# A change to a kernel

A Trainium2 kernel in Tile. Each change is traced through the code before it is run; then its result is given, and at the end why.

## The inputs

From the reference program:

~~~python
kernel_name = 'mk_gnn_preln_d1_gnn_r8_e6f850'
def setup_inputs(seed: int=0):
    np.random.seed(seed)
    _w = jnp.asarray
    def _rec_inputs():
        import jax
        import jax.numpy as jnp
        _gk = jax.random.key(seed)
        x = -0.000202 + 1 * jax.random.normal(jax.random.fold_in(_gk, 1), (12500, 128), jnp.float32)
        _s = jax.random.randint(jax.random.fold_in(_gk, 2), (200000,), 0, 12500, jnp.int32)
        _d = jax.random.randint(jax.random.fold_in(_gk, 3), (200000,), 0, 12500, jnp.int32)
        _loop = jnp.arange(12500, dtype=jnp.int32)
        src = jnp.concatenate([_s, _d, _loop])
        dst = jnp.concatenate([_d, _s, _loop])
        _o = jnp.argsort(dst, stable=True)
        src = src[_o]
        dst = dst[_o]
        edge_attr_20 = -8.62073e-06 + 0.999901 * jax.random.normal(jax.random.fold_in(_gk, 12), (412500, 20), jnp.float32)
        edge_weight = jax.random.uniform(jax.random.fold_in(_gk, 13), (412500,), jnp.float32, 0.0, 0.999999)
        return (x, src, dst, edge_attr_20, edge_weight)
    x, src, dst, edge_attr_20, edge_weight = _rec_inputs()
    def _L0_gnn_setup():
        import jax, jax.numpy as jnp
        import numpy as np
        N_ATOMS = 6250
        N_EDGES = 200000
        N_ATOM_BASIS = 128
        N_RBF = 20
        N_FILTERS = 128
        LOG2 = 0.6931471805599453
        def ssp(x):
            return jax.nn.softplus(x) - LOG2
        key = jax.random.key(seed)
        ks = jax.random.split(key, 16)
        x = jax.random.normal(ks[0], (N_ATOMS, N_ATOM_BASIS), dtype=jnp.float32)
        f_ij = jax.random.normal(ks[1], (N_EDGES, N_RBF), dtype=jnp.float32)
        rcut_ij = jax.random.uniform(ks[2], (N_EDGES,), dtype=jnp.float32)
        idx_i = jnp.sort(jax.random.randint(ks[3], (N_EDGES,), 0, N_ATOMS))
        idx_j = jax.random.randint(ks[4], (N_EDGES,), 0, N_ATOMS)
        s = lambda fi: 1.0 / np.sqrt(fi)
        W_in2f = jax.random.normal(ks[5], (N_ATOM_BASIS, N_FILTERS), dtype=jnp.float32) * s(N_ATOM_BASIS)
        W_f1 = jax.random.normal(ks[6], (N_RBF, N_FILTERS), dtype=jnp.float32) * s(N_RBF)
        b_f1 = jnp.zeros((N_FILTERS,), dtype=jnp.float32)
        W_f2 = jax.random.normal(ks[7], (N_FILTERS, N_FILTERS), dtype=jnp.float32) * s(N_FILTERS)
        b_f2 = jnp.zeros((N_FILTERS,), dtype=jnp.float32)
        W_o1 = jax.random.normal(ks[8], (N_FILTERS, N_ATOM_BASIS), dtype=jnp.float32) * s(N_FILTERS)
        b_o1 = jnp.zeros((N_ATOM_BASIS,), dtype=jnp.float32)
        W_o2 = jax.random.normal(ks[9], (N_ATOM_BASIS, N_ATOM_BASIS), dtype=jnp.float32) * s(N_ATOM_BASIS)
        b_o2 = jnp.zeros((N_ATOM_BASIS,), dtype=jnp.float32)
        return {'x': x, 'f_ij': f_ij, 'rcut_ij': rcut_ij, 'idx_i': idx_i, 'idx_j': idx_j, 'W_in2f': W_in2f, 'W_f1': W_f1, 'b_f1': b_f1, 'W_f2': W_f2, 'b_f2': b_f2, 'W_o1': W_o1, 'b_o1': b_o1, 'W_o2': W_o2, 'b_o2': b_o2}
    _L0_gnn_all = _L0_gnn_setup()
    _L0_gnn_in = {k: v for k, v in _L0_gnn_all.items() if k in ('W_in2f', 'W_f1', 'b_f1', 'W_f2', 'b_f2', 'W_o1', 'b_o1', 'W_o2', 'b_o2')}
    del _L0_gnn_all
    return {'x': x, 'src': src, 'dst': dst, 'edge_attr_20': edge_attr_20, 'edge_weight': edge_weight, 'L0_gnn_W_in2f': _L0_gnn_in['W_in2f'], 'L0_gnn_W_f1': _L0_gnn_in['W_f1'], 'L0_gnn_b_f1': _L0_gnn_in['b_f1'], 'L0_gnn_W_f2': _L0_gnn_in['W_f2'], 'L0_gnn_b_f2': _L0_gnn_in['b_f2'], 'L0_gnn_W_o1': _L0_gnn_in['W_o1'], 'L0_gnn_b_o1': _L0_gnn_in['b_o1'], 'L0_gnn_W_o2': _L0_gnn_in['W_o2'], 'L0_gnn_b_o2': _L0_gnn_in['b_o2']}
~~~

## The kernel

This version passes the check below. Parts that the changes do not touch are left out, as marked.

~~~python
import itertools
import math
from contextlib import ExitStack
import concourse.bass as bass
import concourse.tile as tile
from concourse import mybir
from concourse.ap import dram_disjoint_views
from concourse._compat import with_exitstack
F32 = mybir.dt.float32
BF16 = mybir.dt.bfloat16
F16 = mybir.dt.float16
I32 = mybir.dt.int32
AF = mybir.ActivationFunctionType
ALU = mybir.AluOpType
PSUM = bass.MemoryType.PSUM
P = 128
TG = 16
CH = 512
NCHUNK = TG * P // CH
QT = CH // P
SEGS = (61, 59, 44, 23, 14, 8)
RW = P + 1
# ... lines 23 to 25 left out
ZR = 8
ZN = 2
WR = 32
# ... lines 29 to 42 left out
NEAR = 2 * P
def ceil_div(a, b):
    return -(-a // b)
def sequence(n_edges):
# ... lines 47 to 50 left out
    for g in range(n):
        for _ in range(NCHUNK):
            w = WIN if g in permuted else CH
            off.append(min(e, n_edges))
            size.append(max(0, min(w, n_edges - e)))
# ... lines 56 to 58 left out
def gnn_kernel(
    ctx: ExitStack,
    tc: tile.TileContext,
    x: bass.AP,
    src_t: bass.AP,
    dst_t: bass.AP,
    dst_c: bass.AP,
    rcut_t: bass.AP,
    f_t: bass.AP,
    src_n: bass.AP,
    rcut_n: bass.AP,
    f_n: bass.AP,
    p_f: bass.AP,
    p_i: bass.AP,
    w_in2f: bass.AP,
    w_f1: bass.AP,
    b_f1: bass.AP,
    w_f2: bass.AP,
    b_f2: bass.AP,
    w_o1: bass.AP,
    b_o1: bass.AP,
    w_o2: bass.AP,
    b_o2: bass.AP,
    out: bass.AP,
    n_edges: int,
):
    nc = tc.nc
    N, D = x.shape
    NGA, _, RBF, _ = f_t.shape
# ... lines 88 to 90 left out
    assert D == P and src_n.shape == (P, NT) and max(SETS) * NCHUNK <= P
    NTILE = ceil_div(N, P)
    SUMT = ceil_div(N + P, P)
    parts = next(n for n in range(3, SUMT + 1) if SUMT % n == 0)
    NCH = sum(n > 0 for n in size)
    ends_at = [sum(SEGS[:i + 1]) for i in range(len(SEGS))]
    steps, g = [], 0
    while g < NG:
# ... lines 99 to 104 left out
        if w:
            n = NCHUNK // 2 * w
            beside = sum(own[1:], [])
# ... lines 108 to 113 left out
    place_of = {s: k for k, s in enumerate(steps)}
# ... lines 115 to 117 left out
    NBLK = NTILE
# ... lines 119 to 122 left out
    ROOM = [DEEP * NBLK if d > 1 else FIXED for d in DEPTH]
    assert DEEP == 4 and DEEP * NBLK - FIXED <= ZR
    assert sum(SEGS) == NG
    off = off + [n_edges]
    class Segment:
        def __init__(self, k):
            self.g0 = sum(SEGS[:k])
# ... lines 130 to 137 left out
            ended = [i for i in range(len(SETS)) if permuted[sum(SETS[:i + 1]) - 1] in here]
            assert len(ended) < 2 and sum(SETS) == NPG
# ... lines 140 to 143 left out
            plain = (self.c1 - self.c0 - self.nw) * CH
            apart = 1 - (own[1] - own[0]) / (plain + self.nw * WIN)
            def mean(fixed, width=P):
# ... lines 147 to 151 left out
                return (plain * apart * width / N + self.nw * over) / QT
# ... lines 153 to 158 left out
            self.rows = self.row(NBLK) + P // 2
            self.all = self.rows + self.nw * P
            self.table = tc.dram_tile([self.all, RW], F32, name=f"slots{k}")
            self.views = dram_disjoint_views(self.table[:, :], VIEWS + 1)
# ... lines 163 to 186 left out
    QN = QT * P
    NQ = ceil_div(N, QN)
    NC = NG * NCHUNK
    NPART = ceil_div(NC, P)
    NX = 14
    WP = 3 * WR
    tables = [(0, QN)]
    for q in range(NQ):
        start = max(0, q * QN - NEAR)
        tables.append((start, (q + 1) * QN + NEAR + P - start))
    table_of = []
    for c in range(NC):
        n = off[c] * N // n_edges
        table_of.append(0 if n < QN - NEAR - P else min(n // QN, NQ - 1) + 1)
    ident = sbuf("ident", [P, P])
    eps = sbuf("eps", [P, 1])
    half = sbuf("half", [P, 1])
    win, wf1, wf2, wo1, wo2 = (sbuf(n, [P, P]) for n in ("win", "wf1", "wf2", "wo1", "wo2"))
    bf1, bo1 = (sbuf(n, [P, 1]) for n in ("bf1", "bo1"))
# ... lines 206 to 211 left out
    after = sbuf("after", [P, P], F16)
# ... lines 213 to 216 left out
    zero = sbuf("zero", [P, ZR * RW])
    bad = sbuf("bad", [1, NFLAG])
    w1s = sbuf("w1s", [3 * WR, 3, P], BF16)
    slots_of = sbuf("slots_of", [P, CH], F16)
    every = sbuf("every", [P, P], F16)
    most_over = sbuf("most_over", [P, TG])
    dump = sbuf("dump", [P, QT])
    h3 = tc.dram_tile([NTILE * P, 3 * P], BF16, name="h3")
    h3_t = [tc.dram_tile([r, 3 * P], BF16, name=f"h3_{i}") for i, (_, r) in enumerate(tables)]
    rel_d = tc.dram_tile([NC, CH], BF16, name="rel_d")
    sums = tc.dram_tile([SUMT * P, P], F32, name="sums")
    segs = [Segment(k) for k in range(len(SEGS))]
    sorts = [s for s in segs if s.nw]
    sels, lifts = {}, {}
    for s in sorts:
        if s.T not in sels:
            sels[s.T] = sbuf(f"sel{s.T}", [3 * WR, QT, 4], BF16)
            lifts[s.T] = sbuf(f"lift{s.T}", [P, QT])
    fix = [tc.dram_tile([n * NCHUNK * ROOM[i], RW], F32, name=f"fix{i}")
           for i, n in enumerate(SETS)]
    fix_of = [(i, w) for i, n in enumerate(SETS) for w in range(n * NCHUNK)]
    ln = ctx.enter_context(tc.tile_pool(name="ln", bufs=2))
    state = ctx.enter_context(tc.tile_pool(name="state", bufs=1))
    early_room = state.tile([P, NTILE * P], F32, name="early_room", tag="agg")
# ... lines 241 to 245 left out
    heads = [slice(0, FIRST), slice(FIRST, NC)]
    shifts = [sbuf(f"shift{i}", [1, h.stop - h.start], I32) for i, h in enumerate(heads)]
# ... lines 248 to 250 left out
    base, last_w, strays, kept_in = (early_row(k) for k in range(1, 5))
    def load_x(q):
        n = min(QT, NTILE - q * QT)
        full = min(n, N // P - q * QT)
        xb = ln.tile([P, QT, P], F32, name="xb")
        if full < n:
            nc.vector.memset(xb[:, full:n, :], 0.0)
            nc.sync.dma_start(xb[:N % P, full, :], x[q * QN + full * P:N, :])
        if full:
            nc.sync.dma_start(xb[:, :full, :], x[q * QN:q * QN + full * P, :]
# ... lines 261 to 265 left out
    def bounds(i, engine):
        h = heads[i]
        c0 = h.start
        while c0 < h.stop:
            t = table_of[c0]
            c1 = next((c for c in range(c0, h.stop) if table_of[c] != t), h.stop)
            engine.memset(base[:, c0:c1], float(tables[t][0]))
            engine.memset(last_w[:, c0:c1], float(tables[t][1] - WR))
            c0 = c1
            yield
    def shift(i):
        h = heads[i]
        nc.vector.tensor_sub(strays[:, h], first[:, h], base[:, h])
        nc.vector.tensor_scalar(kept_in[:, h], strays[:, h], 0.0, None, op0=ALU.max)
        nc.vector.tensor_tensor(kept_in[:, h], kept_in[:, h], last_w[:, h], op=ALU.min)
        nc.vector.tensor_copy(shifts[i], kept_in[:, h])
        nc.vector.tensor_tensor(strays[:, h], strays[:, h], kept_in[:, h], op=ALU.not_equal)
        nc.vector.tensor_reduce(bad[:, NFLAG - 1 - i:NFLAG - i], strays[:, h],
                                axis=mybir.AxisListType.X, op=ALU.max)
    def part_load(k):
        c0, n = parts_c[k]
        nc.sync.dma_start(dc[k][:n, :], dst_c[c0:c0 + n, :])
    def relative(k):
        n = parts_c[k][1]
        d0 = ln.tile([P, 1], F32, name="d0")
# ... lines 291 to 295 left out
    def ranges(psum):
        ends = ln.tile([P, 2, NPART], F32, name="ends", bufs=1)
        for i, op in enumerate((ALU.max, ALU.min)):
            for k in range(NPART):
                nc.vector.tensor_reduce(ends[:, i, k:k + 1], rel[:, k, :],
                                        axis=mybir.AxisListType.X, op=op)
                yield
        nc.vector.tensor_scalar(ends[:, 0, :], ends[:, 0, :], float(WR), None, op0=ALU.is_ge)
        nc.vector.tensor_scalar(ends[:, 1, :], ends[:, 1, :], 0.0, None, op0=ALU.is_lt)
        while quads:
            yield
# ... lines 307 to 311 left out
    def constants():
# ... lines 313 to 316 left out
        for j in range(NCHUNK):
            nc.sync.dma_start(wf1[32 * j:32 * j + RBF, :], w_f1)
# ... lines 319 to 322 left out
        for _ in bounds(0, nc.gpsimd):
            pass
        nc.gpsimd.memset(zero, 0.0)
# ... lines 326 to 343 left out
        nc.vector.scalar_tensor_tensor(after, ident, BIG, after, op0=ALU.mult, op1=ALU.add)
# ... lines 345 to 347 left out
    def permute_constants():
# ... lines 349 to 353 left out
        yield
        for q in range(3):
            rows = slice(WR * q, WR * q + RBF)
            w = ln.tile([P, P], F32, name="w_left", bufs=1)[rows, :]
            nc.vector.tensor_copy(w1s[rows, 0, :], wf1[rows, :])
            nc.vector.tensor_sub(w, wf1[rows, :], w1s[rows, 0, :])
            nc.vector.tensor_copy(w1s[rows, 1, :], w)
            nc.vector.tensor_sub(w, w, w1s[rows, 1, :])
            nc.vector.tensor_copy(w1s[rows, 2, :], w)
            yield
        nc.vector.tensor_add(every, after, rest_of)
        for t in range(QT):
            nc.vector.tensor_scalar(dump[:, t:t + 1], spare, float(sorts[0].rows - N + t * P), None,
                                    op0=ALU.add)
        at = ln.tile([P, 1], F32, name="row_at", bufs=1)
        at_i = ln.tile([P, 1], I32, name="row_at_i", bufs=1)
        nc.vector.tensor_scalar(at, spare, -float(N), None, op0=ALU.add)
        nc.vector.tensor_copy(at_i, at)
        nc.vector.tensor_scalar(at_i, at_i, WR - 1, None, op0=ALU.bitwise_and)
        nc.vector.tensor_copy(at, at_i)
        yield
        ind = ln.tile([P, 5], F32, name="ind", bufs=1)
        nc.vector.tensor_scalar(ind, places[:, RBF:RBF + 5], at, None, op0=ALU.is_equal)
        for T in sels:
            edge_t = T * P
            half_t = edge_t / 2
            for t, (e0, e1, c) in enumerate(((1.0, 0.0, -edge_t), (0.5, 0.5, -half_t - 1.0),
# ... lines 381 to 383 left out
                nc.vector.tensor_copy(sels[T][:, t, 0:3], ind[:3 * WR, 0:3])
# ... lines 385 to 388 left out
                nc.vector.scalar_tensor_tensor(sels[T][:, t, 3:4], ind[:3 * WR, 4:5], e1 * P,
                                               w[:3 * WR, 0:1], op0=ALU.mult, op1=ALU.add)
                yield
# ... lines 392 to 403 left out
    def make_h(q, psum, halves=False):
        n = min(QT, NTILE - q * QT)
        xb = early.pop(q, None)
        if xb is None:
            xb = load_x(q)
            for _ in range(6 if halves else 3):
                yield
# ... lines 411 to 415 left out
        if halves:
            yield
# ... lines 418 to 420 left out
        yield
# ... lines 422 to 431 left out
        yield
        if halves:
            yield
# ... lines 435 to 437 left out
        if halves:
            yield
        xT = ln.tile([P, QT, P], F32, name="xT")
        nc.scalar.activation(xT[:, :n, :], xps[:, :n, :], AF.Relu)
        yield
# ... lines 443 to 445 left out
        if halves:
            yield
        left = ln.tile([P, QT, P], F32, name="left")
        nc.scalar.activation(left[:, :n, :], hps[:, :n, :], AF.Copy)
        hb = ln.tile([P, QT, 3, P], BF16, name="hb")
        nc.scalar.activation(hb[:, :n, 0, :], left[:, :n, :], AF.Copy)
        yield
        nc.vector.tensor_sub(left[:, :n, :], left[:, :n, :], hb[:, :n, 0, :])
        if halves:
            yield
        nc.scalar.activation(hb[:, :n, 1, :], left[:, :n, :], AF.Copy)
        yield
        nc.vector.tensor_sub(hb[:, :n, 2, :], left[:, :n, :], hb[:, :n, 1, :])
        for (b, rows), table in zip(tables, h3_t):
            lo = max(0, b - q * QN) // P
            hi = min(n, (b + rows - q * QN) // P)
            if lo < hi:
                r = q * QN + lo * P - b
                nc.sync.dma_start(
                    table[r:r + (hi - lo) * P, :].rearrange("(c p) f -> p c f", p=P),
                    hb[:, lo:hi, :, :].rearrange("p c k f -> p c (k f)"))
                if b + rows == QN:
                    yield
            if q == NQ - 1:
                for r in range(NTILE * P - b, rows, P):
                    if r >= 0:
                        nc.sync.dma_start(table[r:r + P, :],
                                          zero[:, :3 * P // 2].bitcast(BF16))
        nc.sync.dma_start(
            h3[q * QN:q * QN + n * P, :].rearrange("(c p) f -> p c f", p=P),
            hb[:, :n, :, :].rearrange("p c k f -> p c (k f)"))
        yield
    def softplus_parts(a, r, z, bias):
        nc.scalar.activation(a, z, AF.Abs, bias=bias)
        nc.scalar.activation(r, z, AF.Relu, bias=bias)
    def softplus_end(a, r):
        softplus_logs(a)
        nc.vector.tensor_add(r, r, a)
    def softplus_logs(a):
        nc.scalar.activation(a, a, AF.Exp, scale=-1.0)
        nc.scalar.activation(a, a, AF.Ln, bias=half, scale=0.5)
    def x_pieces(t0, n):
# ... lines 488 to 491 left out
        if full:
            pieces.append((P, slice(0, full), slice(n0, n0 + full * P)))
        if rest:
            pieces.append((rest, slice(full, n), slice(n0 + full * P, N)))
        return pieces
    def x_load(xo, pieces):
        for p, cs, rows in pieces:
            nc.sync.dma_start(xo[:p, cs, :], x[rows, :].rearrange("(c p) f -> p c f", p=p))
    def x_bias(xo, pieces):
        for p, cs, rows in pieces:
            xi = xo[:p, cs, :]
            nc.vector.tensor_add(xi, xi, spread(bo2[:p, :], xi.shape[1]))
    def finish(t0, n, sT, quad, psum, z, xs=None, q=0, bank=("v", 3)):
# ... lines 505 to 518 left out
        yield
        nc.vector.scalar_tensor_tensor(r_n, z, nbo1, r_n, op0=ALU.max, op1=ALU.add)
        yield
        if not laid:
            v = psum.tile([P, QT, P], F32, name="v_out", tag=bank[0], bufs=bank[1])
        for i in range(n):
            nc.tensor.matmul(v[:, i, :], r_n[:, i * P:(i + 1) * P], wo2, start=not laid, stop=True,
                             skip_group_check=laid)
        yield
        if xs is not None:
            xo = xs[q]
        for p, cs, rows in pieces:
            xi = xo[:p, cs, :]
            nc.vector.tensor_add(xi, xi, v[:p, cs, :])
        yield
        for p, cs, rows in pieces:
            nc.sync.dma_start(out[rows, :].rearrange("(c p) f -> p c f", p=p), xo[:p, cs, :])
    def anyway(edge, quad, psum):
        before = edge.tile([P, P], F32, name="before", bufs=1)
        nc.vector.tensor_scalar(before, places, float(N), spare, op0=ALU.add, op1=ALU.is_lt)
        none = edge.tile([P, SUMT // parts * P], F32, name="none", bufs=1)
        nc.vector.memset(none, 0.0)
        rows = sums[:, :].rearrange("(p a c) f -> a p (c f)", p=P, a=parts)
        for a in range(parts):
            nc.sync.dma_start(rows[a], none)
        with tc.For_i(0, NGA, 1) as g:
            f = edge.tile([P, CH], F32, name="f")
            for j in range(NCHUNK):
                nc.sync.dma_start(f[32 * j:32 * j + RBF, :],
                                  f_t[bass.ds(g, 1), j].rearrange("b k n -> k (b n)"))
            ends = []
            for name, t in (("src", src_t), ("dst", dst_t)):
                e = edge.tile([P, TG], I32, name=name)
                nc.sync.dma_start(e, t[:, bass.ds(g * TG, TG)])
                ends.append(e)
            rcut = edge.tile([P, TG], F32, name="rcut")
            nc.sync.dma_start(rcut, rcut_t[:, bass.ds(g * TG, TG)])
# ... lines 556 to 559 left out
            for c in range(NCHUNK):
                z = psum.tile([P, 2, CH], F32, name="z")[:, 0, :]
                nc.tensor.matmul(z, wf1[32 * c:32 * c + RBF, :], f[32 * c:32 * c + RBF, :],
# ... lines 563 to 567 left out
            row = edge.tile([P, TG], I32, name="row")
            for t in range(TG):
# ... lines 570 to 572 left out
                same = quad.tile([P, P], F32, name="same")
# ... lines 574 to 578 left out
                                               accum_out=count[:, t:t + 1])
                one = slice(t, t + 1)
                nc.vector.tensor_scalar(other[:, one], src[:, one], -1.0, spare,
                                        op0=ALU.mult, op1=ALU.add)
                nc.vector.scalar_tensor_tensor(other[:, one], count[:, one], 0.0, other[:, one],
                                               op0=ALU.is_gt, op1=ALU.mult)
                nc.vector.tensor_add(row[:, one], other[:, one], src[:, one])
                near = quad.tile([P, 3, P], BF16, name="near")
                nc.gpsimd.indirect_dma_start(
                    out=near.rearrange("p k f -> p (k f)"), out_offset=None, in_=h3[:, :],
                    in_offset=bass.IndirectOffsetOnAxis(ap=ends[1][:, one], axis=0))
                v = psum.tile([P, P], F32, name="v", bufs=3)
                nc.tensor.matmul(v, r[:, c, i * P:(i + 1) * P], wf2, start=True, stop=True)
                hg = quad.tile([P, P], F32, name="hg")
                nc.vector.tensor_add(hg, near[:, 1, :], near[:, 2, :])
                nc.vector.tensor_add(hg, hg, near[:, 0, :])
                m = quad.tile([P, P], F32, name="m")
                nc.vector.tensor_add(m, v, bf2)
                nc.vector.tensor_mul(m, m, hg)
# ... lines 598 to 601 left out
                nc.gpsimd.indirect_dma_start(
                    out=sums[:, :], out_offset=bass.IndirectOffsetOnAxis(ap=row[:, one], axis=0),
                    in_=o, in_offset=None, compute_op=ALU.add)
        for t0 in range(0, NTILE, QT):
            n = min(QT, NTILE - t0)
# ... lines 607 to 614 left out
            for _ in finish(t0, n, sT[:, :n, :].rearrange("p c f -> p (c f)"), quad, psum, z):
# ... lines 616 to 618 left out
    ) as quad, tc.tile_pool(name="psum", bufs=1, space=PSUM) as psum, tc.tile_pool(name="state_ps", bufs=1, space=PSUM) as state_ps:
# ... lines 620 to 626 left out
        bank = state_ps.tile([P, CH], F32, name="count_ps")
        count_ps, room_ps = bank[:, :P // 2].bitcast(F16), bank[:, P // 2:]
        def clear(seg):
            todo = []
            def put(b, e, low):
# ... lines 632 to 634 left out
                for q in range(0, 2 * (e - b), P):
                    n = min(P, 2 * (e - b) - q)
                    for r in range(low, half - low, ZN * ZR):
                        w = min(ZN * ZR, half - low - r)
                        todo.append((
                            v[q:q + n, r * RW:(r + w) * RW].rearrange("r (k f) -> r k f", f=ZR * RW),
                            zero[:n, None, :].to_broadcast([n, w // ZR, ZR * RW]),
                            int(b != seg.b0)))
            full = (NBLK - 1) // BG * BG
            for b, e in ((0, seg.b0), (seg.b0, min(seg.b1, full)), (seg.b1, full)):
                if b < e:
                    put(b, e, seg.low)
            for b in range(full, NBLK):
# ... lines 648 to 650 left out
                for r in range(2):
                    r0 = seg.row(b) + r * half + low
                    todo.append((seg.views[VIEWS][r0:r0 + n * ZR, :]
                                 .rearrange("(q c) f -> q (c f)", c=ZR), zero[:n, :], 1))
# ... lines 655 to 657 left out
        def behind(put, name):
            tc.add_manual_dep(put.ins, name,
                              mybir.DependencyInfo(mybir.DependencyClass.Sync,
                                                   mybir.DependencyReason.DATA),
                              reason="order of scatters")
        def paced(put, k, i, n):
            if k < 2:
                return
            for event, ahead in PACE.get(i, ()) if n > 1 or i else PACE.get(1, PACE.get(0, ())):
                name = behind_of.get((event, min(k + ahead, NCH - 1)))
                if name:
                    behind(put, name)
        class Group:
            by_part = False
            def __init__(self, g):
# ... lines 673 to 675 left out
                if g not in permuted:
                    j = g - sum(p < g for p in permuted)
                    if j % NB == 0:
                        kept["f"] = edge.tile([P, NB, CH], F32, name="f")
                        n = min(NB, NG - NPG - j)
                        nc.sync.dma_start(kept["f"][:, :n, :],
                                          f_n[j:j + n].rearrange("b k n -> k b n"))
# ... lines 683 to 687 left out
                if i == cuts[b]:
                    w = (min(self.seg.g0 + cuts[b + 1], ceil_div(self.seg.c1, NCHUNK)) - g) * TG
                    cols = slice(g * TG, g * TG + w)
# ... lines 691 to 696 left out
                self.at = slice((i - cuts[b]) * TG, (i - cuts[b] + 1) * TG)
# ... lines 698 to 706 left out
                self.near = {}
                self.out = {}
            def rows(self, c):
                k = self.g * NCHUNK + c
                t = table_of[k]
                i = int(k >= FIRST)
                at = k - heads[i].start
                if self.by_part:
                    self.near[c] = edge.tile([P, 3 * P], BF16, name="near_p", bufs=4)[WP:, :]
                else:
                    self.near[c] = edge.tile([WP, P], BF16, name="near", bufs=8)
                start = nc.sync.value_load(shifts[i][0:1, at:at + 1], min_val=0,
                                           max_val=tables[t][1] - WR)
                rows = h3_t[t][bass.ds(start, WR), :]
                if self.by_part:
                    nc.sync.dma_start(self.near[c], rows)
                else:
                    nc.sync.dma_start(self.near[c], rows.rearrange("r (k f) -> (r k) f", f=P))
            def columns(self):
                if len(self.cols) == 3:
                    w, src_i, _ = self.cols
                    part = edge.tile([P, SB * TG], I32, name="part", bufs=1)
                    nc.vector.tensor_scalar(part[:, :w], src_i[:, :w], 7, None,
                                            op0=ALU.logical_shift_right)
                    blk = edge.tile([P, SB * TG], F32, name="blk")
                    nc.vector.tensor_copy(blk[:, :w], part[:, :w])
                    nc.vector.tensor_scalar(src_i[:, :w], src_i[:, :w], P - 1, None,
# ... lines 734 to 755 left out
                                                (seg.T + 1) * P / 2 + half, op0=ALU.mult,
                                                op1=ALU.add)
                    nc.vector.tensor_scalar(start_t[:, :, 3], row_t[:, 1, :, 3],
                                            seg.T * P + P / 2 + BIG - 1.0, None, op0=ALU.add)
                    self.cols += [blk, place, start]
                self.rcut, self.blk, self.place, self.start = (t[:, self.at] for t in self.cols[2:])
            def hidden(self, c):
                z = psum.tile([P, 2, CH], F32, name="z")
                for k in range(2):
                    rows = slice(32 * (c + k), 32 * (c + k) + RBF)
                    nc.tensor.matmul(z[:, k, :], wf1[rows, :], self.f[rows, :],
                                     start=True, stop=True)
                self.pair[c] = z
            def hidden_exp(self, c):
                z = self.pair[c]
                i = (self.g * NCHUNK + c) // 2
                r = quad.tile([P, 2, CH], F32, name="r", bufs=RB)
                nc.scalar.activation(r, z, AF.Exp, bias=bf1, accum_out=exps[:, i:i + 1])
                self.pair[c] = r
            def hidden_log(self, c):
                r = self.pair[c]
# ... lines 777 to 784 left out
            def rank(self, c):
# ... lines 786 to 792 left out
                for i, at in enumerate(seg.cleared):
                    if k != at or k == seg.c0:
# ... lines 795 to 803 left out
                nc.tensor.matmul(free, after, self.inb[c], start=k == seg.c0, stop=False,
                                 skip_group_check=True)
                kept["inb"] = self.inb[c]
            def rank_end(self, c):
# ... lines 808 to 823 left out
                if c == self.n - 1 or self.g == 0 or place_of[self.g, c + 1] > place_of[self.g, c] + 1:
                    w = slice(self.found * QT, (c + 1) * QT)
# ... lines 826 to 831 left out
            def pass_on(self):
                nc.tensor.matmul(free, rest_of, kept["inb"], start=False, stop=False,
                                 skip_group_check=True)
# ... lines 835 to 843 left out
            def window(self, c):
                if c == 0 or self.g == 0:
                    at = self.rel[:, c:c + 1 if self.g == 0 else NCHUNK, :]
                    nc.vector.tensor_scalar(at, at, prow[:WP, :], None, op0=ALU.is_equal)
                self.at_w = self.rel[:, c, :]
            def bias(self, c):
                v = psum.tile([P, QT, P], F32, name="v", bufs=3)
                if self.g * NCHUNK + c < 1:
                    nc.tensor.matmul(v.rearrange("p t f -> p (t f)"),
                                     ones[0:1, :].to_broadcast([1, P]), spread(bf2[0:1, :], QT),
                                     start=True, stop=False, skip_group_check=True)
# ... lines 855 to 857 left out
            def value(self, c, v):
                r = self.pair[c // 2 * 2][:, c % 2, :]
                for i in range(QT):
                    done = nc.tensor.matmul(v[:, i, :], r[:, i * P:(i + 1) * P], wf2,
                                     start=False, stop=True, skip_group_check=True)
                behind_of["value", place_of[self.g, c]] = done.ins.name
                return v
            def pick(self, c, at, ps):
                near = self.near.pop(c)
                for i in range(QT):
                    done = nc.tensor.matmul(ps[:, i, :], at[:, i * P:(i + 1) * P], near,
                                     start=i == 0, stop=i == QT - 1, skip_group_check=True)
                behind_of["pick", place_of[self.g, c]] = done.ins.name
# ... lines 871 to 885 left out
            def put(self, c):
                o = self.out.pop(c)
                views = self.seg.views
                for i in range(QT):
                    j = c * QT + i
                    put = nc.gpsimd.indirect_dma_start(
                        out=views[next(turns) % VIEWS],
                        out_offset=bass.IndirectOffsetOnAxis(ap=self.slot[:, j:j + 1], axis=0),
# ... lines 894 to 896 left out
                    paced(put, place_of[self.g, c], i, QT)
                    due = [self.seg.clears[w] for w, d in enumerate(self.seg.cleared)
                           if i == 0 and self.g * NCHUNK + c == d]
                    for names in due:
                        for name in names:
                            tc.add_manual_dep(
                                put.ins, name,
                                mybir.DependencyInfo(mybir.DependencyClass.Sync,
                                                     mybir.DependencyReason.DATA),
                                reason="cleared slots")
# ... lines 907 to 909 left out
        class Permuted(Group):
            by_part = True
# ... lines 912 to 916 left out
            def hidden(self, c):
                z = psum.tile([P, 2, CH], F32, name="z")
                ev = self.from_.ev[c // 2]
                for k in range(2):
                    for q in range(3):
                        nc.tensor.matmul(z[:, k, :], w1s[:, q, :], ev[:3 * WR, k, :],
# ... lines 923 to 936 left out
            def rank(self, c):
# ... lines 938 to 941 left out
                nc.tensor.matmul(free, after, kept["inb"], start=False, stop=False,
                                 skip_group_check=True)
            def rank_end(self, c):
# ... lines 945 to 955 left out
                if self.g == seg.here[-1] and seg is not sorts[-1]:
                    by = sorts[sorts.index(seg) + 1].rows - seg.all + by
# ... lines 958 to 964 left out
            def pick(self, c, at, ps):
                near = self.near.pop(c)
                for i in range(QT):
                    for q in range(3):
                        done = nc.tensor.matmul(ps[:, i, :], at[:, i * P:(i + 1) * P],
                                                near[:, q * P:(q + 1) * P],
                                                start=i == q == 0, stop=i == QT - 1 and q == 2,
                                                skip_group_check=True)
                behind_of["pick", place_of[self.g, c]] = done.ins.name
# ... lines 974 to 988 left out
            def put(self, c):
                o = self.out.pop(c)
                put = nc.gpsimd.indirect_dma_start(
                    out=self.seg.views[next(turns) % VIEWS],
                    out_offset=bass.IndirectOffsetOnAxis(ap=self.slots[:, c:c + 1], axis=0),
# ... lines 994 to 996 left out
                paced(put, place_of[self.g, c], 0, 1)
                i, w = fix_of[self.from_.w0 + c]
                at = w * ROOM[i]
                statics.append((fix[i][at:at + FIXED, :].rearrange("(t p) f -> p t f", p=P),
                                o[:, 1:, :]))
        statics = []
        class Permute:
            def __init__(self, g):
# ... lines 1005 to 1014 left out
                assert self.early or p - 21 - a > NEXT + HQ * NQ - 6
                self.slabs, self.hot, self.ev, self.inb = {}, {}, {}, {}
                self.plan = plan = {}
                def put(at, phase, f, *args):
                    plan.setdefault((at, phase), []).append(lambda: f(*args))
                put(max(-27 - a, 1 - p), "ready", self.load_ints)
                put(-19 - a, "ready", self.load)
# ... lines 1022 to 1042 left out
            def load(self):
# ... lines 1044 to 1053 left out
                def at(a, n=TG):
# ... lines 1055 to 1116 left out
            def prefix(self):
                self.acc = self.bank()[:, :TG]
                nc.tensor.matmul(self.acc, after, self.o, start=True, stop=False,
                                 skip_group_check=True)
# ... lines 1121 to 1131 left out
            def prepare(self, c):
# ... lines 1133 to 1146 left out
                for j in range(QT):
# ... lines 1148 to 1150 left out
                    at = j * NCHUNK + c
# ... lines 1152 to 1277 left out
        def of(k):
# ... lines 1279 to 1289 left out
        def rows(g, c):
# ... lines 1291 to 1380 left out
        zeros = {}
# ... lines 1382 to 1400 left out
        at = [step_of(seg.c1 - 1) + 10 for seg in segs[:-1]]
# ... lines 1402 to 1412 left out
        for i, c in enumerate(collects[:-1]):
            for u, (_, nb, _, nt) in enumerate(c.units):
                pos = max(pos, at[i])
                todo.append((int(pos), c, u))
                pos += nb * nt / rate[i]
        i, k = 0, todo[0][0]
        while i < len(todo):
            ends = 0
            units[k] = []
            while i < len(todo) and todo[i][0] <= k and len(units[k]) < 2:
                _, c, u = todo[i]
                units[k].append((c, u))
# ... lines 1425 to 1429 left out
        def x_ahead(homes):
            for q, xo in homes:
                pieces = x_pieces(q * QT, min(QT, NTILE - q * QT))
                x_load(xo, pieces)
                xs[q] = xo
                yield
# ... lines 1436 to 1439 left out
        assert XK < NCH - 50
        def early_homes():
            for q in range(NX):
                if q < 6:
                    yield q, quad.tile([P, QT, P], F32, name="xo", bufs=6)
                elif q < 12:
                    yield q, ln.tile([P, QT, P], F32, name="xo", tag=("xb", "xT", "left")[q // 2 - 3],
                                     bufs=2)
                else:
                    t = ln.tile([P, QT, 3, P], BF16, name="xo", tag="hb", bufs=2)
                    yield q, as_quad(t.rearrange("p c k f -> p (c k f)")[:, :2 * CH].bitcast(F32))
        def late_homes():
            t = None
            for q in range(NX, NQ):
# ... lines 1454 to 1464 left out
                yield q, as_quad(t[:, i * CH:(i + 1) * CH])
        def rest():
# ... lines 1467 to 1469 left out
            yield from bounds(1, nc.vector)
            shift(1)
            for k in range(1, NPART):
# ... lines 1473 to 1475 left out
                yield
                yield
                rel_store(k)
                for _ in range(4):
                    yield
            yield from ranges(psum)
            late_biases(psum)
        def side():
            others = rest()
            for i in range(1000):
                if i % HQ == 0 and 2 + i // HQ < NQ:
                    quads.append(make_h(2 + i // HQ, psum, True))
# ... lines 1488 to 1490 left out
                if i >= 5 and next(others, 1) and not quads and 2 + i // HQ >= NQ:
                    return
                yield
# ... lines 1494 to 1496 left out
                yield
        with tc.manual_schedule():
# ... lines 1499 to 1520 left out
            part("rows", 3, rows)
# ... lines 1522 to 1527 left out
            for r in (ranks(2),):
                for _ in r:
# ... lines 1530 to 1536 left out
            for k in range(-3, max(NCH, max(units) + 1)):
                for seg, d in zeros.get(k, ()):
                    put = nc.sync.dma_start(*d[:2])
                    if seg:
                        seg.clears[d[2]].append(put.ins.name)
                now = units.get(k, ())
# ... lines 1543 to 1559 left out
            for _ in x_early:
# ... lines 1561 to 1564 left out
            for q in range(NQ):
                n = min(QT, NTILE - q * QT)
                sT = kept["agg"][:, q * QT:q * QT + n, :].rearrange("p c f -> p (c f)")
                outs.append(finish(q * QT, n, sT, quad, psum, z[:, q % 2, :], xs, q))
            def stages(q):
                for d in (1, 2, 3, 4, 5):
                    if 0 <= q - d < NQ:
                        next(outs[q - d], None)
            def flagged():
# ... lines 1574 to 1576 left out
                yield
                over = room_ps[:1, :1]
                nc.tensor.matmul(over, most, ones, start=True, stop=True)
                yield
# ... lines 1581 to 1609 left out
            for q in range(q, NQ + 5):
                stages(q)
    missed = nc.values_load(flag[0:1, 0:1], min_val=0, max_val=P)
    with tc.If(missed > 0):
        with tc.tile_pool(name="any_e", bufs=2) as edge, tc.tile_pool(
            name="any_q", bufs=2
        ) as quad, tc.tile_pool(name="any_ps", bufs=1, space=PSUM) as psum:
            anyway(edge, quad, psum)
_WEIGHTS = ["W_in2f", "W_f1", "b_f1", "W_f2", "b_f2", "W_o1", "b_o1", "W_o2", "b_o2"]
def kernel(**inputs):
    import numpy as np
    import concourse.bacc as bacc
    from concourse.bass_utils import run_bass_kernel_spmd
    x = np.ascontiguousarray(inputs["x"])
    edge_attr = np.asarray(inputs["edge_attr_20"])
    n_edges, n_rbf = edge_attr.shape
# ... lines 1626 to 1628 left out
    def padded(a, spread=0):
        more = np.arange(pad, dtype=a.dtype) * spread % x.shape[0]
        return np.concatenate([np.asarray(a), more.astype(a.dtype)])
    def by_partition(a):
        return np.ascontiguousarray(a.reshape(-1, P).T)
    dst = np.pad(np.asarray(inputs["dst"]), (0, pad), mode="edge")
    f_t = np.pad(edge_attr, ((0, pad), (0, 0)))
    f_t = f_t.reshape(-1, NCHUNK, CH, n_rbf).transpose(0, 1, 3, 2)
    def chunks(a, mode="constant"):
        a = np.asarray(a)
        out = np.zeros((n_groups * NCHUNK, CH) + a.shape[1:], a.dtype)
        for c, (e, n) in enumerate(zip(off, length)):
            out[c, :n] = a[e:e + n]
            if mode == "edge":
                out[c, n:] = a[min(e + n, len(a)) - 1]
            elif mode == "spread":
                out[c, n:] = np.arange(CH - n) * P % x.shape[0]
        return out
    def windows(a, fill=0):
        a = np.asarray(a)
        out = np.full((len(permuted) * NCHUNK, QT, P) + a.shape[1:], fill, a.dtype)
        for i, g in enumerate(permuted):
            for c in range(NCHUNK):
                e = off[g * NCHUNK + c]
                out[i * NCHUNK + c, :, :PV] = a[e:e + WIN].reshape((QT, PV) + a.shape[1:])
        return out
    p_f = np.zeros((len(permuted) * NCHUNK, P, QT, WR), np.float32)
    p_f[..., :n_rbf] = windows(edge_attr).transpose(0, 2, 1, 3)
    p_f[..., n_rbf] = windows(inputs["edge_weight"]).transpose(0, 2, 1)
    p_i = np.zeros((len(permuted), P, 2 * TG + NCHUNK), np.int32)
    for i, a in enumerate((windows(inputs["src"], 1 << 20), windows(inputs["dst"]))):
        a = a.reshape(len(permuted), NCHUNK, QT, P).transpose(0, 3, 2, 1)
        p_i[:, :, i * TG:(i + 1) * TG] = a.reshape(len(permuted), P, TG)
        if i:
            p_i[:, :, 2 * TG:] = a[:, :1, 0, :]
    plain = [g for g in range(n_groups) if g not in permuted]
    f_n = np.zeros((len(plain), NCHUNK, P // NCHUNK, CH), np.float32)
    f_n[:, :, :n_rbf] = chunks(edge_attr).reshape(
        -1, NCHUNK, CH, n_rbf)[plain].transpose(0, 1, 3, 2)
    arrays = {
        "x": x,
        "src_t": by_partition(padded(inputs["src"], P)),
        "dst_t": by_partition(dst),
        "dst_c": chunks(inputs["dst"], mode="edge"),
        "rcut_t": by_partition(padded(inputs["edge_weight"])),
        "f_t": np.ascontiguousarray(f_t),
        "src_n": by_partition(chunks(inputs["src"], mode="spread").reshape(-1)),
        "rcut_n": by_partition(chunks(inputs["edge_weight"]).reshape(-1)),
        "f_n": f_n.reshape(-1, P, CH),
        "p_f": np.ascontiguousarray(p_f),
        "p_i": np.ascontiguousarray(p_i),
    }
    for name in _WEIGHTS:
        arrays[name] = np.ascontiguousarray(inputs[f"L0_gnn_{name}"])
    nc = bacc.Bacc("TRN2", target_bir_lowering=False, num_devices=1)
    args = [
        nc.dram_tensor(f"in_{k}", a.shape, mybir.dt.from_np(a.dtype), kind="ExternalInput").ap()
        for k, a in arrays.items()
    ]
    args.append(nc.dram_tensor("out_0", x.shape, F32, kind="ExternalOutput").ap())
# ... lines 1689 to 1692 left out
~~~

## The check

Each version is built for the chip and then run in the instruction-level simulator with its race detector on. The run must end, and the outputs must be finite and agree with the reference within bounds. A version can fail by a data race, a semaphore race, a deadlock, NaN or inf, wrong values, a read of memory that it has not written, or a refusal by the build. The simulator fills memory that was never written with NaN and refuses most reads of bytes that still belong to an earlier tile. Tile gives a tile its slot at its first write; tiles of one tag take their slots in the order in which the code first writes them, while other ready work may be reordered; a deadlock over slots is found when the kernel is built.

## Change 1, to the kernel above

~~~diff
--- before.py
+++ after.py
@@ -761,10 +761,12 @@
                 self.rcut, self.blk, self.place, self.start = (t[:, self.at] for t in self.cols[2:])
             def hidden(self, c):
                 z = psum.tile([P, 2, CH], F32, name="z")
-                for k in range(2):
-                    rows = slice(32 * (c + k), 32 * (c + k) + RBF)
-                    nc.tensor.matmul(z[:, k, :], wf1[rows, :], self.f[rows, :],
-                                     start=True, stop=True)
+                n = CH // 2
+                for j in range(NCHUNK):
+                    rows = slice(32 * j, 32 * j + RBF)
+                    nc.tensor.matmul(z[:, j // 2, j % 2 * n:(j % 2 + 1) * n], wf1[rows, :],
+                                     self.f[rows, c // 2 * n:(c // 2 + 1) * n],
+                                     start=True, stop=True, skip_group_check=True)
                 self.pair[c] = z
             def hidden_exp(self, c):
                 z = self.pair[c]
@@ -1662,9 +1664,9 @@
         if i:
             p_i[:, :, 2 * TG:] = a[:, :1, 0, :]
     plain = [g for g in range(n_groups) if g not in permuted]
-    f_n = np.zeros((len(plain), NCHUNK, P // NCHUNK, CH), np.float32)
-    f_n[:, :, :n_rbf] = chunks(edge_attr).reshape(
-        -1, NCHUNK, CH, n_rbf)[plain].transpose(0, 1, 3, 2)
+    f_n = np.zeros((len(plain), 2, 2, P // NCHUNK, NCHUNK // 2, CH // 2), np.float32)
+    f_n[:, :, :, :n_rbf] = chunks(edge_attr).reshape(
+        -1, NCHUNK // 2, 2, 2, CH // 2, n_rbf)[plain].transpose(0, 2, 3, 5, 1, 4)
     arrays = {
         "x": x,
         "src_t": by_partition(padded(inputs["src"], P)),
~~~

### Trace

1. The diff, hunk by hunk.
   - Hunk 1, `Group.hidden`: two matmuls of 512 columns become four of 256. It touches tag `z` (`[P, 2, CH]` F32), `wf1` row strips, `self.f` strips and column halves. It adds `skip_group_check=True`.
   - Hunk 2, host code: `f_n` is built with six axes instead of four, with another transpose. It touches the content of the DRAM array `f_n`; the final shape comes from `f_n.reshape(-1, P, CH)`.

2. Host shapes. `NCHUNK = 16 * 128 // 512 = 4`. The new array is `(plain, 2, 2, 32, 2, 256)`. The source, `chunks(edge_attr)`, has shape `(4 * n_groups, 512, 20)` and reshapes to `(n_groups, 2, 2, 2, 256, 20)`, with axes group, pair, chunk in pair, half of chunk, edge, feature. After `[plain]` and `.transpose(0, 2, 3, 5, 1, 4)` the axes are group, chunk in pair, half, feature, pair, edge: `(plain, 2, 2, 20, 2, 256)`. The target `f_n[:, :, :, :n_rbf]` has exactly that shape. `reshape(-1, P, CH)` gives 2 * 2 * 32 = 128 partitions and 2 * 256 = 512 columns, so the DRAM shape is unchanged and the load `f_n[j:j + n].rearrange("b k n -> k b n")` still fits `kept["f"]`.

3. Does the device read the same edges? Partition strip j holds chunk-in-pair `j // 2`, half `j % 2`; column block p holds pair p.
   - c = 0, j = 0: rows 0:20, columns 0:256, output `z[:, 0, 0:256]`: chunk 0, first half.
   - c = 0, j = 1: rows 32:52, columns 0:256, output `z[:, 0, 256:512]`: chunk 0, second half.
   - c = 0, j = 2: rows 64:84, output `z[:, 1, 0:256]`: chunk 1, first half.
   - c = 2, j = 3: rows 96:116, columns 256:512, output `z[:, 1, 256:512]`: chunk 3, second half.
   
   `value` takes `self.pair[c // 2 * 2][:, c % 2, :]`, so the callers work in even pairs and the result is in the old place. The values, as arithmetic, agree.

4. Who fills the weight strips? `constants` has `for j in range(NCHUNK): nc.sync.dma_start(wf1[32 * j:32 * j + RBF, :], w_f1)`, so strips 0, 32, 64 and 96 hold the same 20 rows. The old code for c = 0 read only strips 0 and 32; the new one also reads 64 and 96, written by that same loop under the same tile name. The rows of `self.f` from the first strip to the last arrive in the one load of all partitions. The line binding `self.f` to `kept["f"]` is left out. No unwritten byte shows here.

5. Operand legality. Starts at partitions 0, 32, 64 and 96 are legal row-tile positions by the Trainium skill's TensorE page. K = 20, M = 128, N = 256; each output is 1024 bytes inside one 2 KiB bank. The scratch name `n` is local to `hidden`. No new tile or pool growth. The build has no visible ground to refuse these operands.

6. The accumulation bits. Does the second `start=True` in a bank destroy the first result? j = 0 writes columns 0:256 of the first bank, and j = 1 clears the bank's bits and writes columns 256:512. Clearing touches bits and not data, and no later matmul adds onto columns 0:256 before `hidden_exp` reads them. So the finished half survives, as far as bits go. `skip_group_check=True` only affects a check on groups.

7. The banks in time. `z` spans two banks: `z[:, 0, :]` and `z[:, 1, :]`, 2 KiB each. Before the change, k = 0 went from row strip `32 * c` to the first bank, and k = 1 from the next strip to the second: two row tiles, two banks. Now the order is
   - j = 0: row tile 0, first bank;
   - j = 1: row tile 32, first bank;
   - j = 2: row tile 64, second bank;
   - j = 3: row tile 96, second bank.
   
   Each output has M = 128, so it covers all four partition quadrants. Are the two writers of one bank held apart?

8. Testing that question. They are neighbours on the TensorE queue, and no wait lies between them: both only need `wf1`, `self.f` and the `z` slot. The Trainium skill's TensorE page says matmuls on distinct row groups run concurrently, with starts about 4 ns apart, against roughly 100 ns or more for 256 columns of streaming. In-order start and completion therefore does not separate their writes. The Trainium skill's PSUM page states that different row tiles cannot access the same bank at the same time and that software must synchronise them. It reports a measured `PSUM_COLLISION` for two row tiles of one tiling mode in one bank and quadrant, disjoint columns being no protection for a bank.

9. Does the framework add the missing order? Between two TensorE instructions it relies on queue order alone, which is enough except across row tiles; the documented remedy is a PSUM tile of its own for each row tile. Here both halves lie in one `z` tile, so nothing printed orders j = 0 against j = 1, nor j = 2 against j = 3. The fault occurs at the first pair of the first plain group and recurs at each pair.

10. Could other matmuls fall between and serialise them? The four are issued in one loop body with no `yield`. Under `tc.manual_schedule()` and one queue, nothing from the printed code sits between j = 0 and j = 1. The weight load for strip 32 targets another row group and may be pulled ahead, which helps the overlap.

11. Compare neighbouring writers. `bias` writes `v` from `ones[0:1, :]` and `value` then writes it with K = 128: those two share row group 0, so they are not disjoint row tiles. In `Permuted.hidden`, `ev[:3 * WR]` has 96 rows starting at 0 for every matmul, again the same rows. `anyway` asks for a new `z` tile per strip. None of these is the same pattern.

12. The other engines. `hidden_exp` reads all of `z` on ScalarE after the last matmul; the dependency covers the whole tile, so all four writers are awaited. Slot reuse of `z` by the next `hidden` is behind that read. No semaphore line changed, and no wait cycle is added.

13. Weighing. Layout, values, weights, shapes and slots hold. The remaining fault is two concurrent row-tile writes into one PSUM bank, present in every plain pair whatever the rest of the schedule does. The doubt is only whether the simulator's race detector tracks row tiles within TensorE; if it does not, the numbers would come out right. The forecast is a PSUM bank conflict, reported as a race, at the first `hidden`.

Verdict before the run: it fails with a data race (chance of passing: 27 in 100).

### Result

The version failed with a data race.

~~~text
PsumBankConflict: PSUM bank conflict (core 0): PE WRITE(z_251) and the earlier PE WRITE(z_251) both use PSUM bank 1, partitions 0-31, and nothing orders them: the earlier instruction is PE instruction #6 and engine PE is only synchronized with PE instructions through #1. PSUM collision: two Tensor Engine matmuls from different row tiles (stationary operands at SBUF partitions 0 and 32, tiling mode 32x128) write the same PSUM bank quadrant (partitions 0-127 and 0-127) without ordering. The PE array runs different row tiles of one tiling mode concurrently; on trn2 this is NRT error 1004 (PSUM_COLLISION) at 4 or more fp32 columns per matmul and silently wrong sums at 1-2 columns.
Prior Instruction I-252 :  PE Matmult wait:S[DMAHW3_49]>=32 out=[dt.float32@z_251_set:[[1024, 128], [1, 256]]] in=[dt.float32@f_233_set:[[1024, 20], [1, 256]], dt.float32@wf1_62_set:[[128, 20], [1, 128]]] start_tensor_calc=True stop_tensor_calc=True tile_size=(32, 128) tile_position=(0, 0) 
Current Instruction I-253 :  PE Matmult wait:S[DMAHW0_49]>=32 out=[dt.float32@z_251_set+256:[[1024, 128], [1, 256]]] in=[dt.float32@f_233_set+32768:[[1024, 20], [1, 256]], dt.float32@wf1_62_set+4096:[[128, 20], [1, 128]]] start_tensor_calc=True stop_tensor_calc=True tile_size=(32, 128) tile_position=(32, 0) 
~~~

## Trying a fix

Steps 7 to 9 found this fault: PE `I-252` (row tile 0, columns from 0) and PE `I-253` (row tile 32, `z_251_set+256`) are j = 0 and j = 1 of `hidden`, both in bank 1, with PE synchronized only through #1. A completion wait must separate each bank's two writers, j = 2 and j = 3 included.

~~~diff
--- before.py
+++ after.py
@@ -763,9 +763,13 @@
                 z = psum.tile([P, 2, CH], F32, name="z")
                 n = CH // 2
-                for j in range(NCHUNK):
+                written = {}
+                for j in (0, 2, 1, 3):
                     rows = slice(32 * j, 32 * j + RBF)
-                    nc.tensor.matmul(z[:, j // 2, j % 2 * n:(j % 2 + 1) * n], wf1[rows, :],
+                    done = nc.tensor.matmul(z[:, j // 2, j % 2 * n:(j % 2 + 1) * n], wf1[rows, :],
                                      self.f[rows, c // 2 * n:(c // 2 + 1) * n],
                                      start=True, stop=True, skip_group_check=True)
+                    if j % 2:
+                        behind(done, written[j // 2])
+                    written[j // 2] = done.ins.name
                 self.pair[c] = z
             def hidden_exp(self, c):
~~~

The order 0, 2, 1, 3 lets two row tiles write two different banks, and `behind` asks for a `Sync` wait on completion before the same bank is written again. Each dependency points backwards in the queue, so it adds no cycle. No tile grows and the values keep their places. The main risk is that the framework treats a `Sync` dependency within TensorE as queue order and emits no wait; `behind` is printed only for scatters. Passing seems somewhat more likely than not. Chance of passing: 68 in 100.

The patched version failed with a data race.

~~~text
PsumBankConflict: PSUM bank conflict (core 0): PE WRITE(z_251) and the earlier PE WRITE(z_251) both use PSUM bank 1, partitions 0-31, and nothing orders them: the earlier instruction is PE instruction #6 and engine PE is only synchronized with PE instructions through #1. PSUM collision: two Tensor Engine matmuls from different row tiles (stationary operands at SBUF partitions 0 and 32, tiling mode 32x128) write the same PSUM bank quadrant (partitions 0-127 and 0-127) without ordering. The PE array runs different row tiles of one tiling mode concurrently; on trn2 this is NRT error 1004 (PSUM_COLLISION) at 4 or more fp32 columns per matmul and silently wrong sums at 1-2 columns. Order the two with a semaphore wait, or put them on different banks. (neuron-cc's scheduler fences such pairs, in a pass concourse does not run; Tile serializes the accesses to each PSUM bank.)
[cut]
~~~

### A second try, on top of the first

The first try's cause was right, but its patch fell short: the printed part still names PE instruction #6 in bank 1, row tiles 0 and 32, with PE synchronized only through #1, and the rest is cut. The `Sync` dependency from one PE matmul to another likely left only queue order. j = 0 and j = 1 therefore still write one bank with no wait, and so do j = 2 and j = 3 in the next; the column split of `hidden` set this off. A repair has to supply a wait that passes through another engine. A Vector copy from column 0 to column `n` of both banks needs j = 0 and j = 2 finished, and j = 1 and j = 3 overwrite what it wrote, so they must wait for it. It needs no new tile. No other printed place pairs row tiles within one bank with no wait between them.

~~~diff
--- before.py
+++ after.py
@@ -763,13 +763,11 @@
                 z = psum.tile([P, 2, CH], F32, name="z")
                 n = CH // 2
-                written = {}
                 for j in (0, 2, 1, 3):
+                    if j == 1:
+                        nc.vector.tensor_copy(z[:, :, n:n + 1], z[:, :, 0:1])
                     rows = slice(32 * j, 32 * j + RBF)
-                    done = nc.tensor.matmul(z[:, j // 2, j % 2 * n:(j % 2 + 1) * n], wf1[rows, :],
+                    nc.tensor.matmul(z[:, j // 2, j % 2 * n:(j % 2 + 1) * n], wf1[rows, :],
                                      self.f[rows, c // 2 * n:(c // 2 + 1) * n],
                                      start=True, stop=True, skip_group_check=True)
-                    if j % 2:
-                        behind(done, written[j // 2])
-                    written[j // 2] = done.ins.name
                 self.pair[c] = z
             def hidden_exp(self, c):
~~~

The copy reads bytes written by j = 0 and j = 2, and writes bytes that j = 1 and j = 3 write again, so data dependencies force PE to Vector to PE waits. The matmuls with `start=True` overwrite the copied values, so no number changes. Every wait points backwards in program order and no memory is added. The remaining risks are an access-tracking or scheduling limit and a second conflict hidden behind the first; both seem smaller than the gain. Chance of passing: 83 in 100.

The patched version passed the check.

The run confirms that the Vector copy supplies the missing order; on a chip the patched version was not run. It cures the fault. The four strips and the `f_n` layout stay, but the overlap of all four writers goes: j = 0 may still overlap j = 2, and j = 1 may overlap j = 3. At most two of a pair's writers overlap, as in the kernel before change 1. One copy for both banks also holds j = 1 behind j = 2, more order than the banks need. That the framework reduced the first try's `Sync` dependency to queue order remains an inference. The two tries call a wait the thing a repair must supply, which is too strict: the message also allows putting the two matmuls on different banks.

## Why change 1 failed

The deciding rule is on the PSUM page of the Trainium skill: different row tiles may not write one bank × quadrant at the same time, and software must order them. Before the change each chunk of a pair had one row tile and one bank of its own, `z[:, k, :]`, so within a pair queue order was enough.

A chip would be harmed too: the page measures error 1004 on trn2 at 4 or more fp32 columns, and each matmul here writes 256. This kernel on a chip: not run.

The trace in hindsight. The forecast of a data race was right, and steps 7 to 9 decided it.

Step 8 has "no wait lies between them", which is false as worded: I-253 carries `S[DMAHW0_49]>=32`. That wait is on a DMA and does not order I-253 behind I-252, so the finding stands.

Step 4 left the binding of `self.f` open. The operand `f_233_set+32768` settles it for strip 32, since 32 * 1024 = 32768.

Step 13 doubted whether the checker tracks row tiles; the message shows that it does. The failing run did not reach the value agreement of steps 2 and 3. The patched version keeps that mapping and passed, which bears it out. The runs showed no second fault.

To carry over. When a change splits small-K matmuls over more row strips, list the row tile and the PSUM bank of each output. Two row tiles of one tiling mode in one bank × quadrant need a completion wait or an explicit drain between them, or separate banks, even at disjoint columns.
